# A change to a kernel

A Trainium2 kernel in Tile for eight cores. Each change is traced through the code before it is run; then its result is given, and at the end why.

## The reference

~~~python
import numpy as np
import jax
import jax.numpy as jnp
def _softmax(x, axis=-1):
    return jax.nn.softmax(x, axis=axis)
def _gelu(x):
    return jax.nn.gelu(x, approximate=True)
def _silu(x):
    return jax.nn.silu(x)
def _sigmoid(x):
    return jax.nn.sigmoid(x)
def _layernorm(x, axis=-1, eps=1e-5):
    m = jnp.mean(x, axis=axis, keepdims=True)
    v = jnp.var(x, axis=axis, keepdims=True)
    return (x - m) / jnp.sqrt(v + eps)
def _scatter_add(tgt, idx, src, axis=0):
    return tgt.at[idx].add(src)
def _segment_sum(src, seg, n):
    return jax.ops.segment_sum(src, seg, n)
kernel_name = 'mk_adj_resnorm_d1_adj_512_9267eb'
def setup_float32(seed: int = 0):
    np.random.seed(seed)
    _w = jnp.asarray
    def _rec_inputs():
        import jax
        import jax.numpy as jnp
        _gk = jax.random.key(0)
        x = -0.0002928 + 1 * jax.random.normal(jax.random.fold_in(_gk, 1), (16, 1024, 512), jnp.float32)
        _w = (1.0 + jnp.arange(1024, dtype=jnp.float32)) ** -0.5
        _w = _w / _w.mean()
        _pij = jnp.clip(0.00390625 * _w[:, None] * _w[None, :], 0.0, 1.0)
        _a = jax.random.uniform(jax.random.fold_in(_gk, 2), (1024, 1024)) < _pij
        _af = _a.astype(jnp.float32)
        adj = _af
        return x, adj
    x, adj = _rec_inputs()
    def _L0_gnn_setup():
        import jax, jax.numpy as jnp
        import numpy as np
        B, N, D, H = (4, 2048, 512, 8)
        HD = D // H
        key = jax.random.key(0)
        ks = jax.random.split(key, 10)
        x = jax.random.normal(ks[0], (B, N, D), dtype=jnp.float32)
        adj = (jax.random.uniform(ks[1], (N, N)) < 0.1).astype(jnp.float32)
        s = 1.0 / np.sqrt(D)
        Wq = jax.random.normal(ks[2], (D, D), dtype=jnp.float32) * s
        Wk = jax.random.normal(ks[3], (D, D), dtype=jnp.float32) * s
        Wv = jax.random.normal(ks[4], (D, D), dtype=jnp.float32) * s
        Wo = jax.random.normal(ks[5], (D, D), dtype=jnp.float32) * s
        bq = jnp.zeros((D,), jnp.float32)
        bk = jnp.zeros((D,), jnp.float32)
        bv = jnp.zeros((D,), jnp.float32)
        bo = jnp.zeros((D,), jnp.float32)
        return {'x': x, 'adj': adj, 'Wq': Wq, 'bq': bq, 'Wk': Wk, 'bk': bk, 'Wv': Wv, 'bv': bv, 'Wo': Wo, 'bo': bo}
    _L0_gnn_all = _L0_gnn_setup()
    _L0_gnn_in = {k: v for k, v in _L0_gnn_all.items() if k in ('Wq', 'bq', 'Wk', 'bk', 'Wv', 'bv', 'Wo', 'bo', )}
    del _L0_gnn_all
    return {
        "x": x,
        "adj": adj,
        "L0_gnn_Wq": _L0_gnn_in["Wq"],
        "L0_gnn_bq": _L0_gnn_in["bq"],
        "L0_gnn_Wk": _L0_gnn_in["Wk"],
        "L0_gnn_bk": _L0_gnn_in["bk"],
        "L0_gnn_Wv": _L0_gnn_in["Wv"],
        "L0_gnn_bv": _L0_gnn_in["bv"],
        "L0_gnn_Wo": _L0_gnn_in["Wo"],
        "L0_gnn_bo": _L0_gnn_in["bo"],
    }
def reference_float32(x, adj, L0_gnn_Wq, L0_gnn_bq, L0_gnn_Wk, L0_gnn_bk, L0_gnn_Wv, L0_gnn_bv, L0_gnn_Wo, L0_gnn_bo):
    import jax
    import jax.numpy as jnp
    def _L0_gnn_ref(x, adj, Wq, bq, Wk, bk, Wv, bv, Wo, bo):
        import jax, jax.numpy as jnp
        import numpy as np
        B, N, D, H = (4, 2048, 512, 8)
        HD = D // H
        b, n, d = x.shape
        q = (x @ Wq + bq).reshape(b, n, H, HD)
        k = (x @ Wk + bk).reshape(b, n, H, HD)
        v = (x @ Wv + bv).reshape(b, n, H, HD)
        scores = jnp.einsum('bqhd,bkhd->bhqk', q, k) / jnp.sqrt(jnp.float32(HD))
        scores = scores + (1.0 - adj)[None, None, :, :] * -1000000000.0
        attn = jax.nn.softmax(scores, axis=-1)
        out = jnp.einsum('bhqk,bkhd->bqhd', attn, v).reshape(b, n, d)
        return out @ Wo + bo
    x = _layernorm(x + _L0_gnn_ref(x, adj, L0_gnn_Wq, L0_gnn_bq, L0_gnn_Wk, L0_gnn_bk, L0_gnn_Wv, L0_gnn_bv, L0_gnn_Wo, L0_gnn_bo), axis=-1)
    return x
def setup_inputs():
    return {k: jnp.asarray(v).astype(jnp.bfloat16) for k, v in setup_float32(0).items()}
def reference(**inputs):
    out = reference_float32(**{k: v.astype(jnp.float32) for k, v in inputs.items()})
    return jax.tree.map(lambda v: v.astype(jnp.bfloat16), out)
~~~

## The kernel

This version passes the check below.

~~~python
import concourse.bass as bass
import concourse.tile as tile
from concourse import mybir
from concourse.kernels.custom_comms.operand import get_peer_info
from concourse.libnrt import PhysicalAddress, logical_to_physical_core_id
from contextlib import ExitStack
BF = mybir.dt.bfloat16
F32 = mybir.dt.float32
ALU = mybir.AluOpType
AF = mybir.ActivationFunctionType
ET = mybir.EngineType
N, D, H, HD = 1024, 512, 8, 64
NB = 2
KT = N // 128
BIG = 3.0e38
TINY = 1.0e-30
EPS = 1e-5
CHUNKS = ((512, 512), (512, 256, 128, 128))
PT_BUFS = 10
SB0 = 12
ON_ACT = [(1, 4), (1, 5), (1, 6), (1, 7)]
BUFS = {"m": 2, "s": 3, "pt": PT_BUFS}
LEAD0, LEAD1, V0, VLEAD, VSTEP, BKEY, OKEY, OSTEP = 1.5, 2.5, .2, 4, .5, 2, 2, .6
GROUPS = [(0, 1), (2, 3), (4, 5), (6, 7), (8, 9), (10,), (11,), (12,), (13,), (14,), (15,)]
def input_shard_spec():
    return {"x": (("core_a", "core_b", "hbm"), None, None)}
AT_X = {(0, 0): 4.1, (0, 1): 7.9, (1, 0): 21.0, (1, 1): 23.0}
AT_W = {"K0": 4.9, "Q0": 5.7, "K": 14.4, "Q": 15.6, "V": 9.6, "O": 26.0}
AT_M = (13.2, 19.5)
SMIN, SHUN, HOR = 3, 3, -1
def stages(chunks):
    return [(b, p, sum(qs[:i]), qn) for b, qs in enumerate(chunks) for i, qn in enumerate(qs) for p in range(H // 2)]
def plan_tasks():
    tasks = {}
    def add(name, eng, dur, deps, key, alloc=None, free=None, at=0.0, lag=0.0):
        tasks[name] = dict(eng=eng, dur=dur, deps=list(deps), key=key, alloc=alloc, free=free, at=at, lag=lag)
    STAGES = stages(CHUNKS)
    first = {}
    for s, (b, p, q0, qn) in enumerate(STAGES):
        for k in (("K", b, p), ("Q", b, p, q0 // 512), ("V", b)):
            first.setdefault(k, s)
    for (k, b, *a), s in first.items():
        early = s - (LEAD1 if b else LEAD0)
        if k in "KQ":
            for h in range(2) if k == "K" else a[1:]:
                nm = (k, b, a[0], h)
                at = max(AT_X[(b, h)], AT_W[k if a[0] else k + "0"])
                add(nm, "PE", 1.05, [], early + (.1 * h if k == "K" else .05), alloc="m", at=at)
                add((k + "e", *nm[1:]), "DVE", .66, [nm], s, free="m", at=6.3)
        else:
            for kt in range(KT):
                add(("V", b, kt), "PE", 1.05, [], V0 + .1 * kt if s == 0 else s - VLEAD + VSTEP * kt, alloc="m",
                    at=max(AT_X[(b, kt // 4)], AT_W["V"]))
                add(("Ve", b, kt), "ACT", .478, [("V", b, kt)], s, free="m")
    for h in range(2):
        add(("MP", h), "DVE", 1.135, [], 0, at=AT_M[h])
    add(("B", 0), "PE", 1.05, [], BKEY, alloc="m", at=AT_W["O"])
    add(("Be", 0), "DVE", .6, [("B", 0)], 0, free="m")
    add(("B", 1), "PE", .27, [("Be", 0)], BKEY, alloc="m")
    add(("Be", 1), "DVE", .6, [("B", 1)], 0, free="m")
    for i in range(4):
        add(("P", i), "POOL", 4.0, [("Be", 1)], i, at=AT_W["O"] + 7)
    need = {}
    for s, (b, p, q0, qn) in enumerate(STAGES):
        nu, nk = qn // 64, 512 // qn
        for u in range(nu):
            halves = {kt // 4 for kt in range(u * nk, u * nk + nk)}
            add(("S", s, u), "PE", .263, [("Ke", b, p, h) for h in halves] + [("Qe", b, p, q0 // 512)], s, alloc="s")
            add(("X", s, u), "ACT", .904, [("S", s, u)], s + .5, alloc="pt" if u % 2 == 0 else None, free="s")
            if u % 2:
                add(("M", s, u // 2), "DVE", 1.135 if qn == 512 else 1.2,
                    [("X", s, u - 1), ("X", s, u), ("MP", q0 // 512)], s + .5)
        parts = max(1, qn // 256)
        per = qn // 128 // parts
        for part in range(parts):
            add(("AV", s, part), "PE", .54 * per, [("M", s, i) for i in range(nu // 2)] + [("Ve", b, kt) for kt in range(KT)],
                s + 1, alloc="m", free="pt" if part == parts - 1 else None)
            add(("N", s, part), "DVE", .25 + .15 * per, [("AV", s, part)], s, free="m")
            for j in range(per):
                need.setdefault((b, q0 // 128 + part * per + j), []).append((s, q0 // 128, ("N", s, part)))
    for (b, qt), d in need.items():
        s, qt0, _ = max(d)
        key = s + OKEY + OSTEP * (qt - qt0)
        add(("T", b, qt), "PE", .27, [n for _, _, n in d], key, alloc="m")
        add(("Te", b, qt), "ACT", .48, [("T", b, qt)], 0, free="m")
        add(("O", b, qt), "PE", 1.05, [("Te", b, qt), ("P", 2 * b + qt // 4)], key + .01, alloc="m")
        add(("Y", b, qt), "DVE", .6, [("O", b, qt)], 0, free="m")
        add(("L", b, qt), "DVE", .75, [("Y", b, qt)], 0)
        done = ("L", b, qt)
        if (b, qt) in ON_ACT:
            done = ("Z", b, qt)
            add(done, "ACT", .48, [("L", b, qt)], 0, lag=1.0)
        add(("G", b, qt), "DMA", 4.0, [done], 8 * b + qt, lag=3.5 if done[0] == "Z" else 7.0)
    return tasks
def plan_order(tasks, bufs, lat=.13, switch=.11, log=None):
    users, waits, ready = {}, {}, {}
    pend = {"PE": set(), "ACT": set(), "DVE": set(), "POOL": set(), "DMA": set()}
    for n, t in tasks.items():
        waits[n] = len(t["deps"])
        ready[n] = t["at"]
        for d in t["deps"]:
            users.setdefault(d, []).append(n)
        if not t["deps"]:
            pend[t["eng"]].add(n)
    units = [n[1:] for n in tasks if n[0] == "S"]
    s_next = x_next = 0
    clock = {e: 0.0 for e in pend}
    count = {k: 0 for k in bufs}
    freed = {k: {} for k in bufs}
    slot = {}
    rows = False
    order = []
    def free_at(tag, ahead=0):
        i = count[tag] + ahead - bufs[tag]
        return 0.0 if i < 0 else freed[tag].get(i)
    while len(order) < len(tasks):
        best = None
        for e in pend:
            cands = []
            for n in pend[e]:
                if n[0] == "S" and n[1:] != units[s_next] or n[0] == "X" and n[1:] != units[x_next]:
                    continue
                st = max(clock[e], ready[n])
                if tasks[n]["alloc"]:
                    at = free_at(tasks[n]["alloc"])
                    if at is None:
                        continue
                    st = max(st, at)
                cands.append((st, n))
            if cands:
                st = min(c[0] for c in cands)
                if best is None or st < best[0]:
                    best = (st, e, sorted((tasks[n]["key"], n) for t, n in cands if t <= st + 1e-9))
        st, e, now = best
        name = now[0][1]
        if e == "PE":
            sc = [n for _, n in now if n[0] == "S"]
            rest = [n for _, n in now if n[0] != "S"]
            if rest:
                name = rest[0]
            if sc:
                nfree = 0
                while nfree < bufs["s"]:
                    at = free_at("s", nfree)
                    if at is None or at > st:
                        break
                    nfree += 1
                if rows or nfree >= SMIN or not rest or nfree and nfree >= SHUN and clock["ACT"] <= st + HOR:
                    name = sc[0]
        t = tasks[name]
        end = st + t["dur"]
        if e == "PE" and (name[0] == "S") != rows:
            rows = not rows
            end += switch
        clock[e] = end
        order.append(name)
        if log is not None:
            log.append((st, end, e, name))
        pend[e].discard(name)
        s_next = min(s_next + (name[0] == "S"), len(units) - 1)
        x_next = min(x_next + (name[0] == "X"), len(units) - 1)
        if t["alloc"]:
            slot[(t["alloc"], name)] = count[t["alloc"]]
            count[t["alloc"]] += 1
        if t["free"] == "pt":
            for d in t["deps"]:
                if d[0] == "M":
                    freed["pt"][slot[("pt", ("X", d[1], 2 * d[2]))]] = end + lat
        elif t["free"]:
            freed[t["free"]][slot[(t["free"], t["deps"][0])]] = end + lat
        for d in users.get(name, []):
            waits[d] -= 1
            ready[d] = max(ready[d], end + tasks[d]["lag"] + (lat if tasks[d]["eng"] != e else 0.0))
            if waits[d] == 0:
                pend[tasks[d]["eng"]].add(d)
    return order
def kernel(tc: tile.TileContext, ins: dict, outs: list) -> None:
    nc = tc.nc
    out = outs[0]
    x = ins["x"]
    stage_dram = nc.dram_tensor("stage_dram", [SB0, 8, 128, D], BF, kind="Internal")
    groups = [list(range(8))]
    pid = nc.sync.partition_id()
    STAGES = stages(CHUNKS)
    order = plan_order(plan_tasks(), BUFS)
    with ExitStack() as es:
        P = lambda **k: es.enter_context(tc.tile_pool(**k))
        const = P(name="const", bufs=1)
        work = P(name="work", bufs=3)
        pp = P(name="pp", bufs=PT_BUFS)
        sps = P(name="sps", bufs=3, space=bass.MemoryType.PSUM)
        mps = P(name="mps", bufs=2, space=bass.MemoryType.PSUM)
        W = {n: const.tile([128, 4, D], BF, name=n) for n in ("Wv", "Wo")}
        W0 = {n: const.tile([128, 4, 128], BF, name=n + "0") for n in ("Wk", "Wq")}
        W1 = {n: const.tile([128, 4, D - 128], BF, name=n + "1") for n in ("Wk", "Wq")}
        xT = [const.tile([128, 4, N], BF, name=f"xT{b}") for b in range(NB)]
        xb = [const.tile([128, KT, D], BF, name=f"xb{b}") for b in range(NB)]
        mask = const.tile([128, KT, N], BF, name="mask")
        bqk = [const.tile([128, 4], BF, name=f"bqk{i}") for i in range(3)]
        bo_r = const.tile([1, D], BF, name="bo_r")
        ident = const.tile([128, 128], BF, name="ident")
        ones_r = const.tile([1, 128], BF, name="ones_r")
        warm = const.tile([128, 512], BF, name="warm")
        def wload(eng, t, n, c0=0, c1=D):
            eng.dma_start(out=t[:], in_=ins["L0_gnn_" + n][:, c0:c1].rearrange("(c p) n -> p c n", p=128))
        def tload(dst, src, hh):
            nc.sync.dma_start_transpose(out=dst[:, :, hh * 512:(hh + 1) * 512], in_=src[hh * 512:(hh + 1) * 512, :])
        def bload(eng, i, n):
            with nc.allow_non_contiguous_dma(reason="bias columns"):
                eng.dma_start(out=bqk[i][:], in_=ins["L0_gnn_" + n][:].rearrange("(c p) -> p c", p=128))
        nc.gpsimd.memset(warm[:], 0.0)
        tload(xT[0], x[0, :, :], 0)
        wload(nc.scalar, W0["Wk"], "Wk", 0, 128)
        wload(nc.scalar, W0["Wq"], "Wq", 0, 128)
        bload(nc.scalar, 0, "bq")
        bload(nc.scalar, 1, "bk")
        tload(xT[0], x[0, :, :], 1)
        wload(nc.sync, W["Wv"], "Wv")
        tload(mask, ins["adj"], 0)
        wload(nc.sync, W1["Wk"], "Wk", 128, D)
        wload(nc.sync, W1["Wq"], "Wq", 128, D)
        tload(mask, ins["adj"], 1)
        tload(xT[1], x[1, :, :], 0)
        tload(xT[1], x[1, :, :], 1)
        wload(nc.sync, W["Wo"], "Wo")
        bload(nc.sync, 2, "bv")
        nc.sync.dma_start(out=bo_r[:], in_=ins["L0_gnn_bo"][:].unsqueeze(0))
        for b in range(NB):
            for hh in range(2):
                nc.sync.dma_start(out=xb[b][:, hh * 4:hh * 4 + 4, :],
                                  in_=x[b, hh * 512:hh * 512 + 512, :].rearrange("(t p) d -> p t d", p=128))
        bqk_f = const.tile([128, 2, 4], F32, name="bqk_f")
        nc.gpsimd.memset(ones_r[:], 1.0)
        mhalf = const.tile([128, 1], F32, name="mhalf")
        nc.gpsimd.memset(mhalf[:], -0.5)
        nc.gpsimd.memset(ident[:], 0.0)
        nc.gpsimd.affine_select(out=ident[:], in_=ident[:], pattern=[[-1, 128]], compare_op=ALU.not_equal,
                                fill=1.0, base=0, channel_multiplier=1)
        V = [const.tile([128, KT, H, 65], BF, name=f"V{b}") for b in range(NB)]
        for b in range(NB):
            nc.gpsimd.memset(V[b][:, :, :, 64:65], 1.0)
        rz_all = const.tile([128, NB, KT, H], F32, name="rz_all")
        qT, kT, attn = {}, {}, {}
        arrive = const.tile([128, 16 - SB0, 8, D], BF, name="arrive")
        cB = const.tile([128, D], BF, name="cB")
        crow = const.tile([1, D], BF, name="crow")
        held = {}
        def bank(name):
            held[name] = t = mps.tile([128, 512], F32, name="m", tag="m")
            return t
        def do_MP(hh):
            nc.vector.tensor_scalar(mask[:, :, hh * 512:(hh + 1) * 512], mask[:, :, hh * 512:(hh + 1) * 512],
                                    BIG, TINY, op0=ALU.mult, op1=ALU.max)
        def proj(w, name, b, p, h):
            store, tag = (kT, "kT") if w == "Wk" else (qT, "qT")
            if (b, p) not in store:
                store[(b, p)] = work.tile([128, N], BF, name=tag, tag=tag, bufs=5)
            ps = bank(name)
            for c in range(4):
                nc.tensor.matmul(ps[:], lhsT=(W0[w][:, c, :] if p == 0 else W1[w][:, c, (p - 1) * 128:p * 128]), rhs=xT[b][:, c, h * 512:(h + 1) * 512],
                                 start=c == 0, stop=c == 3)
        def do_K(b, p, h):
            proj("Wk", ("K", b, p, h), b, p, h)
        def do_Q(b, p, h):
            proj("Wq", ("Q", b, p, h), b, p, h)
        def do_Ke(b, p, h):
            nc.vector.tensor_scalar(kT[(b, p)][:, h * 512:(h + 1) * 512], held.pop(("K", b, p, h))[:],
                                    bqk_f[:, 1, p:p + 1], None, op0=ALU.add)
        def do_Qe(b, p, h):
            nc.vector.tensor_scalar(qT[(b, p)][:, h * 512:(h + 1) * 512], held.pop(("Q", b, p, h))[:],
                                    bqk_f[:, 0, p:p + 1], None, op0=ALU.add)
        def do_V(b, kt):
            ps = bank(("V", b, kt))
            for c in range(4):
                nc.tensor.matmul(ps[:], lhsT=xT[b][:, c, kt * 128:(kt + 1) * 128], rhs=W["Wv"][:, c, :],
                                 start=c == 0, stop=c == 3)
        def do_Ve(b, kt):
            nc.scalar.activation(V[b][:, kt, :, 0:64], held.pop(("V", b, kt))[:].rearrange("p (h d) -> p h d", h=H), AF.Copy)
        def do_B(i):
            ps = bank(("B", i))
            if i == 0:
                for c in range(4):
                    nc.tensor.matmul(ps[0:1, :], lhsT=bqk[2][:, c:c + 1], rhs=W["Wo"][:, c, :], start=c == 0, stop=c == 3)
            else:
                nc.tensor.matmul(ps[:], lhsT=ones_r[:], rhs=crow[:], start=True, stop=True)
        def do_Be(i):
            ps = held.pop(("B", i))
            if i == 0:
                nc.vector.tensor_tensor(crow[:], ps[0:1, :], bo_r[:], op=ALU.add)
            else:
                nc.vector.tensor_copy(cB[:], ps[:])
        def do_P(i):
            xs = xb[i // 2][:, i % 2 * 4:i % 2 * 4 + 4, :]
            nc.gpsimd.tensor_tensor(xs, xs, cB[:].unsqueeze(1).to_broadcast([128, 4, D]), op=ALU.add)
        ptiles = {}
        def do_S(s, u):
            b, p, q0, qn = STAGES[s]
            held[("S", s, u)] = ps = sps.tile([128, 2, 512], F32, name="s", tag="s")
            nk = 512 // qn
            for i in range(nk):
                kt = u * nk + i
                for h in range(2):
                    nc.tensor.matmul(ps[:, h, i * qn:(i + 1) * qn],
                                     lhsT=kT[(b, p)][h * 64:(h + 1) * 64, kt * 128:(kt + 1) * 128],
                                     rhs=qT[(b, p)][h * 64:(h + 1) * 64, q0:q0 + qn], start=True, stop=True)
        def do_X(s, u):
            if u % 2 == 0:
                ptiles[(s, u // 2)] = pp.tile([128, 2, 2, 512], BF, name="pt", tag="pt")
            nc.scalar.activation(ptiles[(s, u // 2)][:, u % 2, :, :], held.pop(("S", s, u))[:], AF.Exp, scale=0.125)
        def do_M(s, up):
            b, p, q0, qn = STAGES[s]
            pt = ptiles[(s, up)]
            if qn == 512:
                m = mask[:, 2 * up:2 * up + 2, q0:q0 + 512].unsqueeze(2).to_broadcast([128, 2, 2, 512])
                nc.vector.tensor_tensor(pt[:], pt[:], m, op=ALU.min)
            else:
                nk = 512 // qn
                for i in range(2):
                    kt = (2 * up + i) * nk
                    m = mask[:, kt:kt + nk, q0:q0 + qn].unsqueeze(1).to_broadcast([128, 2, nk, qn])
                    v = pt[:, i, :, :].rearrange("p h (k q) -> p h k q", k=nk)
                    nc.vector.tensor_tensor(v, v, m, op=ALU.min)
        def do_AV(s, part):
            b, p, q0, qn = STAGES[s]
            held[("AV", s, part)] = ps = mps.tile([128, 2, 2, 65], F32, name="m", tag="m")
            nk = 512 // qn
            for j in range(min(2, qn // 128)):
                q = (part * 2 + j) * 128
                for h in range(2):
                    for kt in range(KT):
                        u, i = kt // nk, kt % nk
                        nc.tensor.matmul(ps[:, j, h, :], lhsT=ptiles[(s, u // 2)][:, u % 2, h, i * qn + q:i * qn + q + 128],
                                         rhs=V[b][:, kt, 2 * p + h, :], start=kt == 0, stop=kt == KT - 1)
        def do_N(s, part):
            b, p, q0, qn = STAGES[s]
            ps = held.pop(("AV", s, part))
            qt = q0 // 128 + part * 2
            if (b, qt // 2) not in attn:
                attn[(b, qt // 2)] = work.tile([128, 2, D], BF, name="attn", tag="attn", bufs=6)
            nj = min(2, qn // 128)
            rz = rz_all[:, b, qt:qt + nj, 2 * p:2 * p + 2]
            nc.vector.reciprocal(rz, ps[:, 0:nj, :, 64])
            at = attn[(b, qt // 2)][:, qt % 2:qt % 2 + nj, p * 128:(p + 1) * 128]
            nc.vector.tensor_tensor(at.rearrange("p j (h d) -> p j h d", h=2),
                                    ps[:, 0:nj, :, 0:64], rz.unsqueeze(3).to_broadcast([128, nj, 2, 64]), op=ALU.mult)
        def do_T(b, qt):
            held[("T", b, qt)] = tp = mps.tile([128, 4, 128], BF, name="m", tag="m")
            for p in range(4):
                nc.tensor.transpose(tp[:, p, :], attn[(b, qt // 2)][:, qt % 2, p * 128:(p + 1) * 128], ident[:])
        def do_Te(b, qt):
            held[("aT", b, qt)] = aT = work.tile([128, 4, 128], BF, name="aT", tag="aT", bufs=3)
            nc.scalar.activation(aT[:], held.pop(("T", b, qt))[:], AF.Copy)
        def do_O(b, qt):
            aT = held.pop(("aT", b, qt))
            ps = bank(("O", b, qt))
            for p in range(4):
                nc.tensor.matmul(ps[:], lhsT=aT[:, p, :], rhs=W["Wo"][:, p, :], start=p == 0, stop=p == 3)
        def do_Y(b, qt):
            held[("Y", b, qt)] = y = work.tile([128, D], F32, name="y", tag="y", bufs=4)
            nc.vector.tensor_tensor(y[:], held.pop(("O", b, qt))[:], xb[b][:, qt, :], op=ALU.add)
        with tc.collective(replica_groups=groups, shared_outs=[stage_dram[:, :, :, :], arrive[:]], sems=len(GROUPS)) as cc:
            def do_L(b, qt):
                y = held.pop(("Y", b, qt))
                st = work.tile([128, 6], F32, name="st", tag="st")
                nc.vector.bn_stats(st[:], y[:])
                mv = work.tile([128, 2], F32, name="mv", tag="mv")
                nc.vector.bn_aggr(mv[:], st[:])
                rs = work.tile([128, 3], F32, name="rs", tag="rs")
                nc.gpsimd.tensor_scalar_add(rs[:, 1:2], mv[:, 1:2], EPS)
                nc.gpsimd.tensor_tensor(rs[:, 0:1], rs[:, 1:2], mhalf[:], op=ALU.pow)
                o = work.tile([128, D], BF, name="o", tag="o", bufs=4)
                if (b, qt) in ON_ACT:
                    nc.gpsimd.tensor_scalar(rs[:, 2:3], mv[:, 0:1], rs[:, 0:1], -1.0, op0=ALU.mult, op1=ALU.mult)
                    held[("L", b, qt)] = (y, rs, o)
                else:
                    nc.gpsimd.tensor_scalar(o[:], y[:], mv[:, 0:1], rs[:, 0:1], op0=ALU.subtract, op1=ALU.mult)
                    send(b * 8 + qt, o)
            def do_Z(b, qt):
                y, rs, o = held.pop(("L", b, qt))
                nc.scalar.activation(o[:], y[:], AF.Identity, scale=rs[:, 0:1], bias=rs[:, 2:3])
                send(b * 8 + qt, o)
            def send(i, o):
                b, t = i // 8, i % 8
                gi = [k for k, g in enumerate(GROUPS) if i in g][0]
                nc.sync.dma_start(out=out[b, t * 128:(t + 1) * 128, :], in_=o[:], cond=pid == 0)
                for arm in tc.SwitchCoreId([ET.Pool], n=256):
                    r = arm.logical % 8
                    phys0 = logical_to_physical_core_id(arm.logical - r, arm.node_id_4)
                    dst = PhysicalAddress.from_phys(phys0, node_id=arm.node_id_4)
                    if r:
                        info = get_peer_info(arm.pa, dst)
                        to = stage_dram[i, r, :, :] if i < SB0 else arrive[:, i - SB0, r, :]
                        cc.remote_dma(to, o[:], remote_sem=cc.sems[gi], pid=info.peer_pid,
                                      routing_id=info.peer_routing_id, dma_engine_mask=info.peer_dma_mask)
                    else:
                        if i == 0:
                            cc.wait_entry_barrier(synchronizes=[stage_dram[:, :, :, :], arrive[:]])
                        if i == GROUPS[gi][-1]:
                            tot = 0
                            for rr in range(1, 8):
                                src = PhysicalAddress.from_phys(
                                    logical_to_physical_core_id(arm.logical + rr, arm.node_id_4), node_id=arm.node_id_4)
                                tot += bin(get_peer_info(src, arm.pa).peer_dma_mask).count("1")
                            g = GROUPS[gi]
                            cc.wait_inc(cc.sems[gi], len(g) * tot, acquire=[
                                stage_dram[g[0]:g[-1] + 1, :, :, :] if i < SB0 else arrive[:, g[0] - SB0:g[-1] - SB0 + 1, :, :]])
                if i == GROUPS[gi][-1]:
                    for ii in GROUPS[gi]:
                        t = ii % 8
                        dst = out[:, t * 128:(t + 1) * 128, :].rearrange("(r b) p d -> b p r d", b=2)[b][:, 1:8, :]
                        src = (stage_dram[ii, 1:8, :, :].rearrange("r p d -> p r d") if ii < SB0 else arrive[:, ii - SB0, 1:8, :])
                        nc.sync.dma_start(out=dst, in_=src, cond=pid == 0)
            with tc.manual_schedule(engines={ET.PE, ET.Activation, ET.DVE}):
                wps = mps.tile([128, 512], F32, name="m", tag="m")
                for i in range(8):
                    nc.tensor.matmul(wps[:], lhsT=warm[:, 0:128], rhs=warm[:], start=True, stop=True)
                for i in range(2):
                    nc.vector.tensor_copy(bqk_f[:, i, :], bqk[i][:])
                do = {k[3:]: f for k, f in locals().items() if k.startswith("do_")}
                for name in order:
                    if name[0] in do:
                        do[name[0]](*name[1:])
~~~

## The check

Each version is built for the chip and then run in the instruction-level simulator with its race detector on. The run must end, and the outputs must be finite and agree with the reference within bounds. A version can fail by a data race, a semaphore race, a deadlock, NaN or inf, wrong values, a read of memory that it has not written, or a refusal by the build. The simulator fills memory that was never written with NaN and refuses most reads of bytes that still belong to an earlier tile. Tile gives a tile its slot at its first write; tiles of one tag take their slots in the order in which the code first writes them, while other ready work may be reordered; a deadlock over slots is found when the kernel is built.

## Change 1, to the kernel above

~~~diff
--- before.py
+++ after.py
@@ -15,6 +15,7 @@
 BIG = 3.0e38
 TINY = 1.0e-30
 EPS = 1e-5
+RZ_MIN, RZ_MAX = 1.0e-30, 1.0e20
 CHUNKS = ((512, 512), (512, 256, 128, 128))
 PT_BUFS = 10
 SB0 = 12
@@ -90,6 +91,8 @@
         if (b, qt) in ON_ACT:
             done = ("Z", b, qt)
             add(done, "ACT", .48, [("L", b, qt)], 0, lag=1.0)
+        if (b, qt) == (NB - 1, KT - 1):
+            add(("F",), "DVE", .7, [n for _, _, n in d], 60)
         add(("G", b, qt), "DMA", 4.0, [done], 8 * b + qt, lag=3.5 if done[0] == "Z" else 7.0)
     return tasks
 def plan_order(tasks, bufs, lat=.13, switch=.11, log=None):
@@ -179,6 +182,7 @@
     out = outs[0]
     x = ins["x"]
     stage_dram = nc.dram_tensor("stage_dram", [SB0, 8, 128, D], BF, kind="Internal")
+    redo_dram = nc.dram_tensor("redo_dram", [8, 128, 16, D], BF, kind="Internal")
     groups = [list(range(8))]
     pid = nc.sync.partition_id()
     STAGES = stages(CHUNKS)
@@ -187,9 +191,10 @@
         P = lambda **k: es.enter_context(tc.tile_pool(**k))
         const = P(name="const", bufs=1)
         work = P(name="work", bufs=3)
-        pp = P(name="pp", bufs=PT_BUFS)
-        sps = P(name="sps", bufs=3, space=bass.MemoryType.PSUM)
-        mps = P(name="mps", bufs=2, space=bass.MemoryType.PSUM)
+        main = es.enter_context(ExitStack())
+        pp = main.enter_context(tc.tile_pool(name="pp", bufs=PT_BUFS))
+        sps = main.enter_context(tc.tile_pool(name="sps", bufs=3, space=bass.MemoryType.PSUM))
+        mps = main.enter_context(tc.tile_pool(name="mps", bufs=2, space=bass.MemoryType.PSUM))
         W = {n: const.tile([128, 4, D], BF, name=n) for n in ("Wv", "Wo")}
         W0 = {n: const.tile([128, 4, 128], BF, name=n + "0") for n in ("Wk", "Wq")}
         W1 = {n: const.tile([128, 4, D - 128], BF, name=n + "1") for n in ("Wk", "Wq")}
@@ -229,6 +234,16 @@
             for hh in range(2):
                 nc.sync.dma_start(out=xb[b][:, hh * 4:hh * 4 + 4, :],
                                   in_=x[b, hh * 512:hh * 512 + 512, :].rearrange("(t p) d -> p t d", p=128))
+        lim = const.tile([128, KT], F32, name="lim")
+        ones_c = const.tile([128, 1], BF, name="ones_c")
+        nc.gpsimd.memset(ones_c[:], 1.0)
+        for t in range(KT):
+            arow = work.tile([128, N], BF, name="arow", tag="arow", bufs=1)
+            nc.sync.dma_start(out=arow[:], in_=ins["adj"][t * 128:(t + 1) * 128, :])
+            w = N // 2
+            while w:
+                nc.gpsimd.tensor_tensor(arow[:, 0:w] if w > 1 else lim[:, t:t + 1], arow[:, 0:w], arow[:, w:2 * w], op=ALU.add)
+                w //= 2
         bqk_f = const.tile([128, 2, 4], F32, name="bqk_f")
         nc.gpsimd.memset(ones_r[:], 1.0)
         mhalf = const.tile([128, 1], F32, name="mhalf")
@@ -243,6 +258,8 @@
         qT, kT, attn = {}, {}, {}
         arrive = const.tile([128, 16 - SB0, 8, D], BF, name="arrive")
         cB = const.tile([128, D], BF, name="cB")
+        safe = const.tile([128, 2], F32, name="safe")
+        safe8 = const.tile([128, 8, 2], F32, name="safe8")
         crow = const.tile([1, D], BF, name="crow")
         held = {}
         def bank(name):
@@ -358,7 +375,8 @@
         def do_Y(b, qt):
             held[("Y", b, qt)] = y = work.tile([128, D], F32, name="y", tag="y", bufs=4)
             nc.vector.tensor_tensor(y[:], held.pop(("O", b, qt))[:], xb[b][:, qt, :], op=ALU.add)
-        with tc.collective(replica_groups=groups, shared_outs=[stage_dram[:, :, :, :], arrive[:]], sems=len(GROUPS)) as cc:
+        with tc.collective(replica_groups=groups, shared_outs=[stage_dram[:, :, :, :], arrive[:], safe8[:], redo_dram[:, :, :, :]],
+                           sems=len(GROUPS) + 2) as cc:
             def do_L(b, qt):
                 y = held.pop(("Y", b, qt))
                 st = work.tile([128, 6], F32, name="st", tag="st")
@@ -379,6 +397,18 @@
                 y, rs, o = held.pop(("L", b, qt))
                 nc.scalar.activation(o[:], y[:], AF.Identity, scale=rs[:, 0:1], bias=rs[:, 2:3])
                 send(b * 8 + qt, o)
+            def do_F():
+                nc.vector.tensor_scalar(lim[:], lim[:], -BIG, BIG, op0=ALU.mult, op1=ALU.add)
+                nc.vector.tensor_scalar(lim[:], lim[:], RZ_MAX, None, op0=ALU.max)
+                ok = work.tile([128, NB, KT, H], F32, name="ok", bufs=1)
+                nc.vector.tensor_tensor(ok[:], rz_all[:], lim[:].unsqueeze(1).unsqueeze(3).to_broadcast([128, NB, KT, H]),
+                                        op=ALU.is_le)
+                nc.vector.scalar_tensor_tensor(ok[:], rz_all[:], RZ_MIN, ok[:], op0=ALU.is_ge, op1=ALU.mult)
+                okf = ok[:].rearrange("p b t h -> p (b t h)")
+                nc.vector.tensor_reduce(safe[:, 0:1], okf, axis=mybir.AxisListType.X, op=ALU.min)
+                nc.vector.tensor_copy(safe[:, 1:2], safe[:, 0:1])
+                cc.remote_dma_broadcast_einops(safe8[:], safe[:], remote_sem=cc.sems[len(GROUPS)], repeat="R p f -> S p R f")
+                cc.wait_inc(cc.sems[len(GROUPS)], 16, acquire=[safe8[:]])
             def send(i, o):
                 b, t = i // 8, i % 8
                 gi = [k for k, g in enumerate(GROUPS) if i in g][0]
@@ -410,6 +440,103 @@
                         dst = out[:, t * 128:(t + 1) * 128, :].rearrange("(r b) p d -> b p r d", b=2)[b][:, 1:8, :]
                         src = (stage_dram[ii, 1:8, :, :].rearrange("r p d -> p r d") if ii < SB0 else arrive[:, ii - SB0, 1:8, :])
                         nc.sync.dma_start(out=dst, in_=src, cond=pid == 0)
+            def redo():
+                with ExitStack() as rs:
+                    R = lambda **k: rs.enter_context(tc.tile_pool(**k))
+                    sb = R(name="redo_sb", bufs=2)
+                    wide = R(name="redo_wide", bufs=2, space=bass.MemoryType.PSUM)
+                    mid = R(name="redo_mid", bufs=2, space=bass.MemoryType.PSUM)
+                    fin = mask[:].rearrange("p (b t) (u d) -> p b (t u) d", b=NB, u=2)
+                    for b in range(NB):
+                        at = sb.tile([128, KT, D], BF, name="at", tag="at", bufs=1)
+                        for p in range(H // 2):
+                            kq = []
+                            for w, i in (("Wk", 1), ("Wq", 0)):
+                                t = sb.tile([128, N], BF, name=w, tag=w, bufs=1)
+                                for h in range(2):
+                                    ps = mid.tile([128, 512], F32, name="o", tag="o")
+                                    for c in range(4):
+                                        nc.tensor.matmul(ps[:], lhsT=(W0[w][:, c, :] if p == 0 else
+                                                                      W1[w][:, c, (p - 1) * 128:p * 128]),
+                                                         rhs=xT[b][:, c, h * 512:(h + 1) * 512], start=c == 0, stop=c == 3)
+                                    nc.vector.tensor_scalar(t[:, h * 512:(h + 1) * 512], ps[:], bqk_f[:, i, p:p + 1], None,
+                                                            op0=ALU.add)
+                                kq.append(t)
+                            for qt in range(KT):
+                                arow = sb.tile([128, N], BF, name="arow", tag="arow")
+                                nc.sync.dma_start(out=arow[:], in_=ins["adj"][qt * 128:(qt + 1) * 128, :])
+                                pen = sb.tile([128, N], F32, name="pen", tag="pen", bufs=1)
+                                nc.vector.tensor_scalar(pen[:], arow[:], -1.0, 1.0e9, op0=ALU.add, op1=ALU.mult)
+                                for h in range(2):
+                                    ps = wide.tile([128, N], F32, name="sc", tag="sc")
+                                    for c in range(2):
+                                        nc.tensor.matmul(ps[:, c * 512:(c + 1) * 512],
+                                                         lhsT=kq[1][h * 64:(h + 1) * 64, qt * 128:(qt + 1) * 128],
+                                                         rhs=kq[0][h * 64:(h + 1) * 64, c * 512:(c + 1) * 512],
+                                                         start=True, stop=True)
+                                    sc = sb.tile([128, N], F32, name="sc", tag="sc", bufs=1)
+                                    nc.vector.scalar_tensor_tensor(sc[:], ps[:], 0.125, pen[:], op0=ALU.mult, op1=ALU.add)
+                                    st = sb.tile([128, 4], F32, name="st", tag="st")
+                                    nc.vector.tensor_reduce(st[:, 0:1], sc[:], axis=mybir.AxisListType.X, op=ALU.max)
+                                    nc.vector.tensor_scalar(sc[:], sc[:], st[:, 0:1], None, op0=ALU.subtract)
+                                    ex = sb.tile([128, N], BF, name="ex", tag="ex", bufs=1)
+                                    nc.scalar.activation(ex[:], sc[:], AF.Exp, accum_out=st[:, 1:2])
+                                    nc.vector.reciprocal(st[:, 2:3], st[:, 1:2])
+                                    tp = mid.tile([128, KT, 128], BF, name="tp", tag="tp", bufs=1)
+                                    for kt in range(KT):
+                                        nc.tensor.transpose(tp[:, kt, :], ex[:, kt * 128:(kt + 1) * 128], ident[:])
+                                    eT = sb.tile([128, KT, 128], BF, name="eT", tag="eT", bufs=1)
+                                    nc.vector.tensor_copy(eT[:], tp[:])
+                                    av = mid.tile([128, 512], F32, name="o", tag="o")
+                                    for kt in range(KT):
+                                        nc.tensor.matmul(av[:, 0:64], lhsT=eT[:, kt, :], rhs=V[b][:, kt, 2 * p + h, 0:64],
+                                                         start=kt == 0, stop=kt == KT - 1)
+                                    nc.vector.tensor_scalar(at[:, qt, (2 * p + h) * 64:(2 * p + h + 1) * 64], av[:, 0:64],
+                                                            st[:, 2:3], None, op0=ALU.mult)
+                        for qt in range(KT):
+                            tp = mid.tile([128, KT, 128], BF, name="tp", tag="tp", bufs=1)
+                            for c in range(4):
+                                nc.tensor.transpose(tp[:, c, :], at[:, qt, c * 128:(c + 1) * 128], ident[:])
+                            aT = sb.tile([128, 4, 128], BF, name="aT", tag="aT")
+                            nc.vector.tensor_copy(aT[:], tp[:, 0:4, :])
+                            ps = mid.tile([128, 512], F32, name="o", tag="o")
+                            for c in range(4):
+                                nc.tensor.matmul(ps[:], lhsT=aT[:, c, :], rhs=W["Wo"][:, c, :], start=c == 0, stop=c == 3)
+                            y = sb.tile([128, D], F32, name="y", tag="y", bufs=1)
+                            nc.vector.tensor_tensor(y[:], ps[:], xb[b][:, qt, :], op=ALU.add)
+                            bs = sb.tile([128, 6], F32, name="bs", tag="bs")
+                            nc.vector.bn_stats(bs[:], y[:])
+                            mv = sb.tile([128, 4], F32, name="mv", tag="mv")
+                            nc.vector.bn_aggr(mv[:, 0:2], bs[:])
+                            nc.gpsimd.tensor_scalar_add(mv[:, 2:3], mv[:, 1:2], EPS)
+                            nc.gpsimd.tensor_tensor(mv[:, 3:4], mv[:, 2:3], mhalf[:], op=ALU.pow)
+                            nc.vector.tensor_scalar(fin[:, b, qt, :], y[:], mv[:, 0:1], mv[:, 3:4], op0=ALU.subtract,
+                                                    op1=ALU.mult)
+                    flat = mask[:].rearrange("p k (u d) -> p (k u) d", u=2)
+                    for b in range(NB):
+                        nc.sync.dma_start(out=out[b, :, :].rearrange("(t p) d -> p t d", p=128),
+                                          in_=flat[:, b * KT:(b + 1) * KT, :], cond=pid == 0)
+                    for arm in tc.SwitchCoreId([ET.Pool], n=256):
+                        r = arm.logical % 8
+                        home = PhysicalAddress.from_phys(logical_to_physical_core_id(arm.logical - r, arm.node_id_4),
+                                                         node_id=arm.node_id_4)
+                        if r:
+                            info = get_peer_info(arm.pa, home)
+                            cc.remote_dma(redo_dram[r, :, :, :], flat, remote_sem=cc.sems[len(GROUPS) + 1],
+                                          pid=info.peer_pid, routing_id=info.peer_routing_id,
+                                          dma_engine_mask=info.peer_dma_mask)
+                        else:
+                            tot = 0
+                            for rr in range(1, 8):
+                                src = PhysicalAddress.from_phys(
+                                    logical_to_physical_core_id(arm.logical + rr, arm.node_id_4), node_id=arm.node_id_4)
+                                tot += bin(get_peer_info(src, arm.pa).peer_dma_mask).count("1")
+                            cc.wait_entry_barrier(synchronizes=[redo_dram[:, :, :, :]])
+                            cc.wait_inc(cc.sems[len(GROUPS) + 1], tot, acquire=[redo_dram[:, :, :, :]])
+                    for r in range(1, 8):
+                        for b in range(NB):
+                            nc.sync.dma_start(out=out[2 * r + b, :, :].rearrange("(t p) d -> p t d", p=128),
+                                              in_=redo_dram[r, :, b * KT:(b + 1) * KT, :], cond=pid == 0)
             with tc.manual_schedule(engines={ET.PE, ET.Activation, ET.DVE}):
                 wps = mps.tile([128, 512], F32, name="m", tag="m")
                 for i in range(8):
@@ -420,3 +547,13 @@
                 for name in order:
                     if name[0] in do:
                         do[name[0]](*name[1:])
+                s1 = work.tile([128, 1], BF, name="s1", bufs=1)
+                nc.vector.tensor_reduce(s1[:], safe8[:].rearrange("p r f -> p (r f)"), axis=mybir.AxisListType.X, op=ALU.min)
+                ps = mps.tile([128, 512], F32, name="m", tag="m")
+                nc.tensor.matmul(ps[0:1, 0:1], lhsT=s1[:], rhs=ones_c[:], start=True, stop=True)
+                nbad = work.tile([1, 1], mybir.dt.int32, name="nbad", bufs=1)
+                nc.vector.tensor_scalar(nbad[:], ps[0:1, 0:1], -1.0, 128.0, op0=ALU.mult, op1=ALU.add)
+            main.close()
+            bad = nc.values_load(nbad[0:1, 0:1], min_val=0, max_val=128)
+            with tc.If(bad > 0):
+                redo()
~~~

### Trace

1. Hunks in order.
 - `RZ_MIN, RZ_MAX`: two constants.
 - Task `("F",)` on DVE, key 60.
 - `redo_dram` in DRAM.
 - `pp`, `sps`, `mps` move to the inner stack `main`.
 - `lim`, `ones_c`, tag `arow` (bufs=1), and a GpSimd halving sum.
 - `safe`, `safe8`.
 - The collective gets two more shared outputs and two more semaphores.
 - `do_F`: the check, a broadcast and a wait.
 - `redo()`: the full fallback, with new pools.
 - Tail: `s1`, a matmul into `m`, `nbad`, `main.close()`, `tc.If`.

2. Planner. `tasks[("F",)]` depends on the N tasks of (1,7), which are the four p stages of the last 128-wide chunk. Does `do_F` read `rz_all` before some earlier N writes it? X units run in stage order, AV carries key s+1, and the last N needs the last X. Earlier AVs are ready sooner with lower keys, and their N tasks have keys below 60. F is therefore placed after all N. `do` collects names starting with `do_`, so `do_F` is dispatched and `redo` is not.

3. SBUF total per partition during the main part, in bytes with 32-byte rounding.
 - Weights: 8192+2048+6144 = 16384. `xT`, `xb` and `mask` add 3×16384, giving 65536.
 - `bqk` 96, then `bo_r`, `ident`, `ones_r` and `warm` 2560: 68192.
 - `lim`, `ones_c`, `bqk_f`, `mhalf` 128: 68320.
 - V 2×8320 = 16640: 84960. `rz_all` 512, `arrive` 32768: 118240. `cB`, `safe`, `safe8`, `crow` 1024+32+64+1024: 120384.
 - Work: kT and qT 20480, attn 12288, aT 3072, y 8192, o 4096, st/mv/rs 288, `arow` 2048, `ok` 512, `s1` and `nbad` 64: 51040.
 - `pp`: 10×4096 = 40960.
 The sum is 212384. The Trainium skill puts usable space on trn2 at about 208 KiB after the descriptor scratch, which is 212992. That leaves a few hundred bytes, so it fits narrowly.

4. Pools of `redo()`. SBUF: at 8192, Wk and Wq 4096, arow 4096, pen 4096, sc 4096, ex 2048, eT 2048, aT 2048, y 2048, about 33 KB with the small ones. This is below the 40960 that `pp` gives back. PSUM: `wide` 2×4 KiB is four banks, `o` two, `tp` one, seven in all, and `main.close()` has returned the earlier eight.

5. Degree sum, `w = N // 2`. First trip: 512 columns add onto columns 0:512. A middle trip has w=32. The last has w=1 and writes `lim[:, t:t + 1]` from columns 0 and 1. Input and output halves are disjoint except for the exact in-place operand, and each Q7 core stays on its own partitions. Both operands are in SBUF, legal for GpSimd. With bufs=1 the next `arow` load waits for t's last add; outputs on the sync queue come far later. All eight columns of `lim` are written before `do_F`. Values are small integer degrees, exact in bf16 up to 256.

6. `do_F`, first line: `tensor_scalar(lim[:], lim[:], -BIG, BIG, op0=ALU.mult, op1=ALU.add)`, with BIG = 3.0e38 and F32 output. Degree 0 gives 3e38. Degree 1 gives -3e38+3e38 = 0. What of degree 2? The product is -6e38, beyond the fp32 range of about 3.4e38, and VectorE computes in fp32, so the result is -inf. Adding 3e38 leaves -inf, and that is stored in `lim`.
 Do such degrees occur? `_pij` gives row i an expected degree near 4·w_i, where w falls from about 16 at row 0 to about 0.5 at row 1023. Row 0 has tens of neighbours, and most rows have two or more. The -inf is written on every schedule.

7. Does a line close it? The next instruction, `tensor_scalar(lim[:], lim[:], RZ_MAX, None, op0=ALU.max)`, turns -inf into 1e20. The final `lim` is finite and the comparison with `rz_all` means what was intended. The clamp is a separate instruction, however, so the infinite value sits in SBUF between the two. The older mask code multiplies only 0 or 1 by BIG and never passes 3e38. If the run examines stored values for inf, the first line fails; if it examines only outputs, the value vanishes.

8. Rest of `do_F`. `ok` is 1 where rz ≤ lim and rz ≥ 1e-30. An isolated row has rz near 1e27 with lim 3e38; others stay well below 1e20. So `safe` is 1. `safe8` is written by the broadcast and read only after `wait_inc(..., 16, acquire=[safe8[:]])`. How many increments each peer posts lies in unseen lines of the collective, and so does how entry is synchronised for `safe8`.

9. Does the wait hang? Every core sends before it waits and each issues the same sequence. The home core's earlier group waits are for sends that the others issue before F, so the printed code shows no cycle.

10. Tail. `s1` is 1 on each partition; the matmul with `ones_c` gives 128 in one bank with start=True. `nbad` = -128+128 = 0. `ones_c` was set by memset. The min into bf16 `s1` is a selection, not a sum. `ps` is read by DVE before `main.close()`. `bad > 0` is false, so `redo()` is built but not executed.

11. Build of `redo()`. Operands checked: the `scalar_tensor_tensor` has one PSUM input, GpSimd touches only SBUF, transposes write bf16 PSUM in even runs, and each accumulating matmul stays within 512 columns. `fin` and `flat` divide the 1024 columns into 2×512 consistently. The nested conditions inside `tc.If` rest on unseen builder lines.

12. Weighing. The only concrete departure is step 6: a certain -inf stored in `lim` for degree ≥ 2, removed one instruction later. It precedes the broadcast and the tail. The tight SBUF sum and the broadcast's increment count are lesser risks. The forecast is that the run will stop on a non-finite value in `lim`, with some chance that only outputs matter and the version passes.

Verdict before the run: it produces NaN or inf (chance of passing: 40 in 100).

### Result

The version produced NaN or inf.

~~~text
concourse.bass_interp.WorkerFailure: Worker process crashed during simulation: 2 (exit code 1), 3 (exit code 1), 4 (exit code 1), 5 (exit code 1), 6 (exit code 1), 7 (exit code 1), 8 (exit code 1)
Worker 2 raised bass_rust.NonfiniteError: lim_150 has 823 nonfinite elements, 80.37109375%
(The other workers' errors are in this exception's `raised`, and on stderr.)
~~~

## Trying a fix

Step 6 found it: the first line of `do_F` overflows for degree 2 and more. `lim_150` is the [128, 8] tile `lim`; 823 of 1024 elements are 80.37109375%. The degree has to be capped at 1 before the multiplication by `-BIG`, so that every stored value stays finite.

~~~diff
--- before.py
+++ after.py
@@ -399,6 +399,6 @@
                 send(b * 8 + qt, o)
             def do_F():
-                nc.vector.tensor_scalar(lim[:], lim[:], -BIG, BIG, op0=ALU.mult, op1=ALU.add)
-                nc.vector.tensor_scalar(lim[:], lim[:], RZ_MAX, None, op0=ALU.max)
+                nc.vector.tensor_scalar(lim[:], lim[:], 1.0, -BIG, op0=ALU.min, op1=ALU.mult)
+                nc.vector.tensor_scalar(lim[:], lim[:], BIG, RZ_MAX, op0=ALU.add, op1=ALU.max)
                 ok = work.tile([128, NB, KT, H], F32, name="ok", bufs=1)
                 nc.vector.tensor_tensor(ok[:], rz_all[:], lim[:].unsqueeze(1).unsqueeze(3).to_broadcast([128, NB, KT, H]),
~~~

Degree 0 now stores a zero and then 3.0e38; any higher degree stores -3.0e38 and then 1.0e20. The bounds are those intended and no value overflows. Instruction count and space are unchanged. What the first fault may have hidden is later: the arrival of the broadcast in `safe8`, whose entry is named in no printed `wait_entry_barrier`, the tail, and the `tc.If`. The pass is more likely than not. Chance of passing: 66 in 100.

The patched version passed the check.

The run confirms that the finite `lim` clears the only reported fault and that nothing behind it fails in the simulator; the patched version was not run on a chip. The patch cures the overflow, adds no ordering and gives up nothing of the change. "Has to be capped" is too strong: comparing the degree with 0 and scaling that flag would also avoid the overflow. The final `lim`, 3.0e38 or 1.0e20, is what the failing lines would also have computed, so the patch removes only the stored infinity and changes no result of the kernel. `redo()` stays unexercised, since by step 10 `nbad` is 0.

## Why change 1 failed

The deciding rules are fp32 range, with fp32 compute inside VectorE as the Trainium skill's VectorE page gives it, and, from the message, that a nonfinite value in an intermediate tile can be refused. Before the change only the mask line multiplied by `BIG`, and its input is 0 or 1.

On a chip the −inf would be replaced by 1e20 one instruction later, so only the checker objects.

The trace in hindsight. The forecast was right, and steps 6 and 7 decided it: both hold. Recounting confirms the 212384 bytes of step 3, a few hundred below about 208 KiB, and the seven banks of step 4.

The message settles step 7's open question: not only outputs are examined. Step 8 left the broadcast's increments to unseen lines; `repeat=` is a push of 2 per sender, 16 in all, matching the wait. How entry is synchronised for `safe8` still rests on lines that are not printed; the passing run reports no race there. Step 9 treats the wait as holding a core, though `wait_inc` by default only declares a count; its finding of no cycle agrees with the passing run. Step 11 left the nested conditions to unseen builder lines; the patched version keeps them, so the build accepts them. The passing run says nothing about the values that `redo()` would compute.

To carry over. When a flag is made by multiplying a count by a constant near the fp32 limit, evaluate the first stored result for counts of 2 and more, since a clamp in a following instruction comes after the infinity is stored and has to read it.
